# A change to a kernel

A Trainium2 kernel in raw Bass. Each change is traced through the code before it is run; then its result is given, and at the end why.

## The inputs

From the reference program:

~~~python
kernel_name = 'mk_prb_d2_jaxref_r8_28e499'
~~~

The reference program's inputs, by name, type and shape:

~~~text
L0_attn_x: float32 [32, 256, 128]
L0_attn_rms_w: float32 [128]
L0_attn_in_proj: float32 [128, 512]
L0_attn_conv_w: float32 [256, 4]
L0_attn_conv_b: float32 [256]
L0_attn_x_proj: float32 [256, 40]
L0_attn_dt_w: float32 [8, 256]
L0_attn_dt_b: float32 [256]
L0_attn_A_log: float32 [256, 16]
L0_attn_D: float32 [256]
L0_attn_out_proj: float32 [256, 128]
L0_ffn_Wr: float32 [128, 8]
L0_ffn_br: float32 [8]
L0_ffn_W1: float32 [8, 128, 512]
L0_ffn_b1: float32 [8, 512]
L0_ffn_W2: float32 [8, 512, 128]
L0_ffn_b2: float32 [8, 128]
L1_attn_Wq_down: float32 [128, 1024]
L1_attn_Wk_down: float32 [128, 1024]
L1_attn_Wv_down: float32 [128, 1024]
L1_attn_Wq_up_c: float32 [64, 4]
L1_attn_Wq_up_e: float32 [64, 4]
L1_attn_Wk_up_c: float32 [64, 4]
L1_attn_Wk_up_e: float32 [64, 4]
L1_attn_Wv_up: float32 [64, 8]
L1_attn_Wc: float32 [128, 128]
L1_ffn_wg: float32 [128, 128]
L1_ffn_we: float32 [128, 128, 128]
~~~

## The kernel

This version passes the check below. Parts that the changes do not touch are left out, as marked.

~~~python
from contextlib import ExitStack
import numpy as np
import concourse.bass as bass
from concourse import mybir
F32 = mybir.dt.float32
BF16 = mybir.dt.bfloat16
ALU = mybir.AluOpType
ACT = mybir.ActivationFunctionType
AX = mybir.AxisListType
P = 128
NTOK = 32 * 256
NT = NTOK // P
D = 128
L = 256
EPS = 1e-5
T0 = 512
J0 = T0 // P
IT0 = NTOK // T0
HALF = 2
S = 16
RANK = 8
E0 = 8
FB = 4
# ... lines 24 to 27 left out
        self.sem, self.per = sem, per
    def at(self, c, k):
        return c * self.per + (2 * self.per + k)
def layer0(nc, ctx, t, dram, b_d):
    def sb(name, shape, dt=F32):
        return ctx.enter_context(nc.sbuf_tensor(name, shape, dt))
    def signal(name, per):
# ... lines 35 to 42 stand in the diff
    A = sb("A", [P, HALF, S]); Dp = sb("Dp", [P, HALF]); outproj = sb("outproj", [P, HALF, D])
# ... lines 44 to 50 stand in the diff
    hi = sb("hi", [3 * S, T0], BF16); rest = sb("rest", [3 * S, T0]); mid = sb("mid", [3 * S, T0], BF16)
    dtB = sb("dtB", [P, T0])
# ... lines 53 to 61 left out
    hT = sb("hT", [P, 2, FB, T0])
    dA = ctx.enter_context(nc.psum_tensor("dA", [P, HALF, T0], F32))
    UP = [ctx.enter_context(nc.psum_tensor(f"UP{i}", [P, 512], F32)) for i in range(2)]
    DN = ctx.enter_context(nc.psum_tensor("DN", [P, 512], F32))
    Cp = [ctx.enter_context(nc.psum_tensor(f"Cp{i}", [P, 512], F32)) for i in range(2)]
    FRO = ctx.enter_context(nc.psum_tensor("FRO", [P, 512], F32))
# ... lines 68 to 72 left out
    hi_done = signal("hi_done", 1); mid_done = signal("mid_done", 1); sp_done = signal("sp_done", 3)
    relu_done = signal("relu_done", E0 * FB); da_ready = signal("da_ready", 2 * S)
    conv_step = signal("conv_step", 8); gate_step = signal("gate_step", 15); z_done = signal("z_done", 2)
    xi_done = signal("xi_done", 1); rest_done = signal("rest_done", 1); cc_done = signal("cc_done", 1)
# ... lines 77 to 87 stand in the diff
        (rmsw[:], dram["L0_attn_rms_w"].rearrange("(p a) -> p a", a=1)),
        (inproj[:], dram["L0_attn_in_proj"]),
        (ident[:], dram["c_ident"]), (identb[:], dram["c_identb"]), (sel[:].rearrange("p a b -> p (a b)"), dram["c_sel"]),
        (tri8[:], dram["c_tri8"]), (split[:], dram["c_split"]),
        (convw[:], dram["L0_attn_conv_w"].rearrange("(h p) k -> p h k", p=P)),
        (convb[:], dram["L0_attn_conv_b"].rearrange("(h p) -> p h", p=P)),
        (dtb[:], dram["L0_attn_dt_b"].rearrange("(h p) -> p h", p=P)),
        (dtw[DT_AT:DT_AT + RANK, :], dram["L0_attn_dt_w"]),
        (A[:], dram["L0_attn_A_log"].rearrange("(h p) s -> p h s", p=P)),
        (Dp[:], dram["L0_attn_D"].rearrange("(h p) -> p h", p=P)),
# ... lines 98 to 115 stand in the diff
            fore(s, 1, 1)
        with eng.Fori(0, IT0 // 2 - 1) as i:
            for k in range(2):
                it, par = i * 2 + (1 + k), 1 - k
                for s in range(S):
                    slot(s, it, par)
                    fore(s, it + 1, 1 - par)
        for s in range(S):
            slot(s, IT0 - 1, 1, final=True)
        end(IT0 - 1, 1)
# ... lines 126 to 138 stand in the diff
            src = b_d[par if k < S // 2 else 1 - par]
            if k == S // 2:
                sp.wait_ge(b_stored.sem, b_stored.at(it + 1, 16))
                sp.sem_inc(sp_paced, 1)
            sp.wait_ge(dbx_ready.sem, dbx_ready.at(it, 2 * k - 2))
            pair = 2 * k % S
            sp.dma_start(Bs[:, k % 2], src[pair:pair + 2, :].unsqueeze(0).to_broadcast([P, 2, T0])).then_inc(b_loaded[k % 2].sem, 16)
        def slot(s, it, par, first=False, final=False):
            if s % 2 == 1 and not (final and s + 3 >= S):
                load_b((s + 3) // 2, it, par)
        def fore(s, n, q):
            if s == 9:
                sp.wait_ge(dt_copied.sem, dt_copied.at(n, 1))
                sp.dma_start(b_d[q], dtB[B_AT:B_AT + S, :]).then_inc(b_stored.sem, 16)
        def start():
# ... lines 154 to 166 stand in the diff
                pe.wait_ge(xT_copied.sem, xT_copied.at(it + 1, 1))
            for f in blocks:
                k = e * FB + f
                pe.wait_ge(relu_done.sem, relu_done.at(it, k - 1))
                nc.tensor.matmul(UP[k % 2][:], W1[:, e % E0, f * P:(f + 1) * P], xnT[:, q, :], start=True, stop=True).then_inc(upf.sem, 1)
        def down(e, it, tiles):
            if tiles[0] == 0:
                pe.wait_ge(relu_done.sem, relu_done.at(it, (e + 1) * FB))
                pe.wait_ge(acc_done.sem, acc_done.at(it, e))
# ... lines 176 to 181 left out
        def output(it, par, last_one=False):
            if not last_one:
                pe.wait_ge(gT_copied.sem, gT_copied.at(it + 1, 1))
            pe.wait_ge(yz_done.sem, yz_done.at(it, 1))
            for j in range(J0):
                nc.tensor.matmul(FRO[:, j * P:(j + 1) * P], gT[:, par, :], b2[:, j, :], start=True, stop=False)
                for h in range(HALF):
                    last = nc.tensor.matmul(FRO[:, j * P:(j + 1) * P], y[:, par, h, j * P:(j + 1) * P], outproj[:, h, :],
                                            start=False, stop=(h == 1))
            last.then_inc(outf.sem, 1)
        def make_c(s, it, par):
            q = par if s < S else 1 - par
            if s == S:
                pe.wait_ge(cc_done.sem, cc_done.at(it + 1, 1))
# ... lines 196 to 201 stand in the diff
            more_up = not (final and s == S - 2)
            if s % 2 == 1:
                down(s // 2, it, range(0, 2))
            elif more_up:
# ... lines 206 to 214 left out
        def fore(s, n, q):
            if s == 1:
                pe.wait_ge(xn_ready.sem, xn_ready.at(n, 2))
                pe.wait_ge(gT_copied.sem, gT_copied.at(n - 1, 1))
                pe.wait_ge(x_done.sem, x_done.at(n - 2, 1))
# ... lines 220 to 256 left out
                nc.tensor.matmul(FRO[:], dtw[DT_AT:DT_AT + RANK, h * P:(h + 1) * P], dtB[DT_AT:DT_AT + RANK, :], start=True, stop=True).then_inc(front.sem, 1)
            elif s == 11:
# ... lines 259 to 276 stand in the diff
                act.wait_ge(delta_done.sem, delta_done.at(it + 1, 1))
            act.wait_ge(scan_done.sem, scan_done.at(it, s))
            for h in range(HALF):
                nc.scalar.activation(dA[:, h, :].rearrange("p (b l) -> p b l", l=L)[:, :, 1:L],
                                     delta[:, q, h, :].rearrange("p (b l) -> p b l", l=L)[:, :, 1:L],
                                     ACT.Exp, scale=A[:, h, s % S:s % S + 1]).then_inc(da_ready.sem, 1)
        def relus(e, it, blocks):
            for f in blocks:
                k = e * FB + f
                act.wait_ge(upf.sem, upf.at(it, k + 1))
                if f == 0:
                    act.wait_ge(downf.sem, downf.at(it, e - 1))
# ... lines 289 to 294 stand in the diff
            if ups:
                relus(s // 2 + 1, it, range(0, 2))
# ... lines 297 to 300 left out
        def fore(s, n, q):
            if s == 2:
                act.wait_ge(upf.sem, upf.at(n - 2, E0 * FB))
                act.wait_ge(front.sem, front.at(n, 1))
                nc.scalar.copy(xnT[:, q, :], FRO[:]).then_inc(xT_copied.sem, 1)
            elif s == 3:
                act.wait_ge(front.sem, front.at(n, 2))
                nc.scalar.copy(xrT[:], FRO[:]).then_inc(xT_copied.sem, 1)
# ... lines 309 to 320 left out
            elif s == 9:
                act.wait_ge(front.sem, front.at(n, 8))
                act.wait_ge(b_stored.sem, b_stored.at(n - 1, 16))
                nc.scalar.copy(dtB[B_AT:DT_AT + RANK, :], FRO[B_AT:DT_AT + RANK, :]).then_inc(dt_copied.sem, 1)
                nc.scalar.copy(hi[:], FRO[0:3 * S, :]).then_inc(hi_done.sem, 1)
            elif s == 10:
                act.wait_ge(rest_done.sem, rest_done.at(n, 1))
                act.wait_ge(cc_done.sem, cc_done.at(n - 1, 1))
                nc.scalar.copy(mid[:], rest[:]).then_inc(mid_done.sem, 1)
            elif s == 12:
                act.wait_ge(outf.sem, outf.at(n - 2, 1))
                act.wait_ge(front.sem, front.at(n, 11))
                nc.scalar.copy(gT[:, q, :], FRO[0:J0 * E0, 0:P]).then_inc(gT_copied.sem, 1)
                act.wait_ge(u_done.sem, u_done.at(n, 2))
                nc.scalar.activation(soft[:], u[:], ACT.Abs).then_inc(sp_done.sem, 1)
                act.wait_ge(sp_done.sem, sp_done.at(n, 1))
                nc.scalar.activation(soft[:], soft[:], ACT.Exp, scale=-1.0).then_inc(sp_done.sem, 1)
# ... lines 338 to 349 stand in the diff
        def make_dbx(s, it, par):
# ... lines 351 to 355 left out
            pool.wait_ge(scan_done.sem, scan_done.at(it, s - 1))
            nc.gpsimd.tensor_tensor(dBx[:, s % 2], dx[:, q], Bs[:, k % 2, s % 2, :].unsqueeze(1).to_broadcast([P, HALF, T0]),
                                    ALU.mult).then_inc(dbx_ready.sem, 1)
        def slot(s, it, par, first=False, final=False):
            if not (final and s + 1 >= S):
                make_dbx(s + 1, it, par)
        def fore(s, n, q):
            def wide(v):
# ... lines 364 to 369 stand in the diff
                pool.wait_ge(xn_ready.sem, xn_ready.at(n, 1))
                nc.gpsimd.tensor_tensor(XN[:], XR[:], wide(rstd), ALU.mult).then_inc(xn_ready.sem, 1)
            elif s == 1:
                pool.wait_ge(xn_ready.sem, xn_ready.at(n, 2))
                nc.gpsimd.tensor_tensor(XR[:], XN[:], wide(rrms), ALU.mult).then_inc(xn_ready.sem, 1)
            elif s == 2:
                pool.wait_ge(x_done.sem, x_done.at(n - 2, 1))
                pool.sem_inc(paced, 1)
# ... lines 378 to 386 left out
        pipeline(fore, lambda: make_dbx(S, -1, 1), slot, lambda it, par: None, pool)
# ... lines 388 to 405 stand in the diff
        nc.vector.tensor_scalar(convb[:], convb[:], 0.5, None, ALU.mult)
# ... lines 407 to 410 left out
        def add(s, it, par):
            if s == 0:
                dve.wait_ge(y_init.sem, y_init.at(it, 1))
            dve.wait_ge(prod_done.sem, prod_done.at(it, s + 1))
            dve.wait_ge(add_done.sem, add_done.at(it, s))
            nc.vector.tensor_tensor(y[:, par], y[:, par], H[:, s % 2], ALU.add).then_inc(add_done.sem, 1)
        def close(it, par):
            add(S - 1, it, par)
            dve.wait_ge(add_done.sem, add_done.at(it, S))
            nc.vector.tensor_tensor(y[:, par], y[:, par], zs[:, par], ALU.mult).then_inc(yz_done.sem, 1)
        def store(it, par):
            dve.wait_ge(outf.sem, outf.at(it, 1))
# ... lines 423 to 428 stand in the diff
            if e == 0:
                dve.wait_ge(xn_ready.sem, xn_ready.at(it, 4))
            for j in range(J0):
                last = nc.vector.scalar_tensor_tensor(FF[:, par, j, :], DN[:, j * P:(j + 1) * P], gate[:, par, j, e:e + 1],
                                                      FF[:, par, j, :], ALU.mult, ALU.add)
            last.then_inc(acc_done.sem, 1)
        def slot(s, it, par, first=False, final=False):
            dve.wait_ge(da_ready.sem, da_ready.at(it, 2 * s + 2))
            dve.wait_ge(dbx_ready.sem, dbx_ready.at(it, s + 1))
            dve.wait_ge(add_done.sem, add_done.at(it, s - 1))
            nc.vector.tensor_tensor_scan(H[:, s % 2].rearrange("p h t -> p (h t)"), dA[:].rearrange("p h t -> p (h t)"),
                                         dBx[:, s % 2].rearrange("p h t -> p (h t)"), 0.0, ALU.mult, ALU.add).then_inc(scan_done.sem, 1)
# ... lines 441 to 449 left out
            dve.wait_ge(scan_done.sem, scan_done.at(it, s + 1))
            dve.wait_ge(cready.sem, cready.at(it, s + 1))
            nc.vector.tensor_tensor(H[:, s % 2], H[:, s % 2], Cp[s % 2][:].unsqueeze(1).to_broadcast([P, HALF, T0]), ALU.mult).then_inc(prod_done.sem, 1)
        def end(it, par):
# ... lines 454 to 463 left out
        def fore(s, n, q):
# ... lines 465 to 469 left out
            if s == 4 or s == 6:
                b = (s - 4) // 2
                dve.wait_ge(front.sem, front.at(n, 3 + 2 * b))
                src, dst = seqs(FRO[:]), seqs(xch[:, b, :])
# ... lines 474 to 488 left out
            elif s == 8:
# ... lines 490 to 493 left out
                nc.vector.tensor_tensor(lg[:], lg[:], over(g4[:, 0, :]), ALU.subtract).then_inc(gate_step.sem, 1)
            elif s == 9:
# ... lines 496 to 503 left out
                tri = tri8[:].rearrange("p (e o) -> p e o", o=E0).unsqueeze(1).to_broadcast([P, J0, E0, E0])
# ... lines 505 to 519 left out
            elif s == 12:
# ... lines 521 to 523 left out
                nc.vector.scalar_tensor_tensor(soft[:], one_w[:], -1.0, soft[:], ALU.add, ALU.subtract).then_inc(log_step.sem, 1)
                dve.wait_ge(log_step.sem, log_step.at(n, 2))
                nc.vector.scalar_tensor_tensor(u[:], u[:], 0.0, soft[:], ALU.max, ALU.subtract).then_inc(log_step.sem, 1)
            elif s == 13:
                dve.wait_ge(sp_done.sem, sp_done.at(n, 3))
                nc.vector.scalar_tensor_tensor(lnw[:], one_w[:], 1.0, lnw[:], ALU.is_gt, ALU.mult).then_inc(log_step.sem, 1)
# ... lines 530 to 537 stand in the diff
GROUPS = 4
HG = HEADS // GROUPS
TERMS = ((0, 0), (0, 1), (0, 2), (1, 0), (1, 1), (2, 0))
KQ = len(TERMS) * DH
# ... lines 542 to 577 stand in the diff
    def signal(name, per):
        return Signal(ctx.enter_context(nc.semaphore(name)), per)
    def sem(name):
# ... lines 581 to 590 stand in the diff
    XN = sb("XN2", [P, 2, J1, D]); XM = sb("XM2", [P, J1, D]); xnT = sb("xnT2", [P, L])
    t1 = sb("t1", [P, 2, L]); t2 = sb("t2", [P, 2, L]); QK = sb("QK", [P, 2, L]); R1 = sb("R1", [P, 2, L])
    SPL = sb("SPL", [P, 3, 2, L], BF16)
# ... lines 594 to 596 left out
    PT = sb("PT", [P, 2, 1536])
# ... lines 598 to 603 left out
    SS = [ctx.enter_context(nc.psum_tensor(f"SS{i}", [P, 1536], F32)) for i in range(2)]
# ... lines 605 to 613 left out
    top = signal("top", 4); rope = signal("rope", 2); route = signal("route", 13); max_done = signal("max_done", 8)
    nm_step = signal("nm_step", 4); epi = signal("epi", 4); x_upd = signal("x_upd", 1)
    xn_ready = signal("xn_ready1", 2); rest = signal("rest1", 3); v_placed = signal("v_placed", 1)
# ... lines 617 to 641 stand in the diff
        def do(piece, *args):
            if piece is not None:
                piece(*args)
        def step(c, par, normed=True, fronted=True, passed1=True, passed2=True, closed=True):
# ... lines 646 to 695 left out
        step(NSEQ - 1, 1, normed=False, fronted=False, passed1=False)
# ... lines 697 to 703 stand in the diff
        sp.wait_ge(stat_step, 1)
        sp.sem_inc(xn_stored.sem, 32)
        sp.sem_inc(parts_out.sem, 32)
        for half in range(2):
            sp.sem_inc(parts_in[half].sem, 2 * 16 * 12)
        sp.sem_inc(nm_out.sem, 32)
        sp.sem_inc(nm_in.sem, 32)
        def norm(c, par):
            sp.wait_ge(xn_ready.sem, xn_ready.at(c, 2))
            sp.dma_start(xn_d.rearrange("(i p) d -> p i d", p=P)[:, bass.ds(c * J1, J1), :], XN[:, par]).then_inc(xn_stored.sem, 16)
            sp.dma_start(WE[:, bass.ds(c * (E1 // NSEQ), E1 // NSEQ), :],
                         dram["L1_ffn_we"].rearrange("e d f -> d e f")[:, bass.ds(c * (E1 // NSEQ), E1 // NSEQ), :]).then_inc(we_loaded, 16)
            sp.dma_start(y_d.rearrange("(p c r) d -> p c (r d)", p=P, c=NSEQ)[:, bass.ds(c, 1), :],
                         zeros[:].unsqueeze(1)).then_inc(yzero, 16)
        def load(half, c, par):
            sp.wait_ge(p2.sem, p2.at(c - 2, 2 * half + 2))
            heads = slice(half * HEADS // 2, (half + 1) * HEADS // 2)
            src = parts_d[par].rearrange("(h d) (r q t) -> d r q h t", d=DH, r=3, q=2)
            for n, term in enumerate(TERMS):
                for q, dst in enumerate((QS, KS)):
                    sp.dma_start(dst[par][DH * n:DH * n + DH, heads, :], src[:, term[q], q, heads, :]).then_inc(parts_in[half].sem, 16)
# ... lines 725 to 743 left out
        schedule(sp, norm=norm, front=front, split=split, pass1=pass1, maxima=maxima)
# ... lines 745 to 747 left out
        sp.wait_ge(yzero, 16 * NSEQ)
    @block.tensor
    def _(pe):
# ... lines 751 to 768 stand in the diff
            if k == 0:
# ... lines 770 to 827 left out
        def values(g, c, par):
# ... lines 829 to 834 left out
            for j in range(HG):
                h, rows = HG * g + j, slice(32 * j, 32 * j + DH + 1)
# ... lines 837 to 884 left out
    @block.scalar
# ... lines 886 to 901 stand in the diff
        def front(k, c, par):
            if k == 0:
                act.wait_ge(fr_x.sem, fr_x.at(c, 1))
                act.wait_ge(fr_rot.sem, fr_rot.at(c - 1, 1))
                nc.scalar.copy(xnT[:], FR[:, 0:L]).then_inc(xT_done.sem, 1)
            elif k == 1:
# ... lines 908 to 910 left out
                nc.scalar.copy(VN[:, par], vg[:, :, 0, :, :]).then_inc(v_done.sem, 1)
        def split(k, c, par):
# ... lines 913 to 915 left out
            nc.scalar.copy(SPL[:, k], (QK if k == 0 else R1)[:]).then_inc(part_done.sem, 1)
        def maxima(c, par):
            act.wait_ge(fr_nm.sem, fr_nm.at(c, 1))
            act.wait_ge(nm_out.sem, nm_out.at(c - 1, 16))
            nc.scalar.copy(NMT[:], FRb[0:3 * HEADS, 0:L]).then_inc(nm_copied.sem, 1)
        def pass2(g, c, par):
            act.wait_ge(p2.sem, p2.at(c, g + 1))
            act.wait_ge(pv.sem, pv.at(c, g - 1))
            nc.scalar.activation(PT[:, g % 2, :], SS[0][:], ACT.Exp, scale=SCALE).then_inc(exp_done.sem, 1)
        def values(g, c, par):
            if g % 2 == 1:
# ... lines 927 to 929 left out
                nc.scalar.copy(OSB[:, 2 * k:2 * k + 2, :], OT[:]).then_inc(ot_copied.sem, 1)
        def epilogue(k, c, par):
            if k == 2:
                act.wait_ge(fr_y.sem, fr_y.at(c, 1))
                act.wait_ge(fr_wc.sem, fr_wc.at(c - 1, 1))
                nc.scalar.copy(yT[:], FR[:, 0:L]).then_inc(yT_done.sem, 1)
        schedule(act, front=front, split=split, maxima=maxima, pass2=pass2, values=values, epilogue=epilogue)
    @block.gpsimd
    def _(pool):
# ... lines 939 to 945 stand in the diff
        for i in range(2):
            nc.gpsimd.memset(V[i][:], 1.0).then_inc(poolset, 1)
        pool.wait_ge(stat_step, 12)
        def norm(c, par):
# ... lines 950 to 953 left out
            nc.gpsimd.tensor_tensor(XM[:], X[:, bass.ds(c * J1, J1), :], wide(mean), ALU.subtract).then_inc(xn_ready.sem, 1)
            pool.wait_ge(xn_ready.sem, xn_ready.at(c, 1))
            nc.gpsimd.tensor_tensor(XN[:, par], XM[:], wide(rstd), ALU.mult).then_inc(xn_ready.sem, 1)
        def split(k, c, par):
            if k == 0:
# ... lines 959 to 961 left out
                nc.gpsimd.tensor_tensor(R1[:], QK[:], SPL[:, 0], ALU.subtract).then_inc(rest.sem, 1)
            else:
                pool.wait_ge(part_done.sem, part_done.at(c, 2))
                nc.gpsimd.tensor_tensor(SPL[:, 2], R1[:], SPL[:, 1], ALU.subtract).then_inc(rest.sem, 1)
        def pass2(g, c, par):
            if g == 0:
                pool.wait_ge(v_done.sem, v_done.at(c, 1))
                pool.wait_ge(pv.sem, pv.at(c - 2, GROUPS))
                pool.sem_inc(pool_paced, 1)
                nc.gpsimd.tensor_copy(V[par][:, :, :, 0:DH], VN[:, par]).then_inc(v_placed.sem, 1)
        schedule(pool, norm=norm, split=split, pass2=pass2)
    @block.vector
    def _(dve):
        for s in (top, rope, route, max_done, nm_step, epi, x_upd):
            dve.sem_inc(s.sem, 2 * s.per)
        nc.vector.memset(OT[:], 0.0)
# ... lines 978 to 984 stand in the diff
            dve.wait_ge(route.sem, route.at(c, k))
        def front(k, c, par):
            fr = FR[:].rearrange("p (q t) -> p q t", q=2)
            tiles = bass.ds(c * J1, J1)
            wide = lambda v: v[:].unsqueeze(1).to_broadcast([P, 2, L])
            if k == 1:
# ... lines 991 to 993 left out
                dve.sem_inc(paced, 1)
# ... lines 995 to 997 left out
                dve.sem_inc(paced, 1)
                for j in range(J1):
                    nc.vector.max_index(ix[:, j, :], mx[:, j, :], FR[:, (2 * j + 1) * P:(2 * j + 2) * P]).then_inc(top.sem, 1)
            elif k == 2:
                dve.wait_ge(fr_qk.sem, fr_qk.at(c, 1))
                dve.wait_ge(rest.sem, rest.at(c - 1, 1))
                nc.vector.tensor_tensor(t1[:], fr, wide(cos), ALU.mult).then_inc(rope.sem, 1)
            elif k == 3:
                dve.wait_ge(fr_rot.sem, fr_rot.at(c, 1))
                nc.vector.tensor_tensor(t2[:], fr, wide(sin), ALU.mult).then_inc(rope.sem, 1)
# ... lines 1008 to 1013 left out
            elif k >= 4:
# ... lines 1015 to 1022 left out
                if j == J1 - 1:
                    nc.vector.tensor_copy(LG[:, tiles, :], mx[:, :, 0:2])
                    nc.vector.tensor_copy(LOC[:, tiles, :], loc[:]).then_inc(route.sem, 1)
        def pass1(g, c, par):
# ... lines 1027 to 1029 left out
            nc.vector.tensor_reduce(NM[:, 0, HG * g:HG * g + HG], SS[1][:, 0:512].rearrange("p (h k) -> p h k", h=HG),
                                    AX.X, ALU.max, negate=True).then_inc(max_done.sem, 1)
# ... lines 1032 to 1060 left out
def experts1(nc, ctx, t, dram, scratch, out):
    def sb(name, shape, dt=F32):
        return ctx.enter_context(nc.sbuf_tensor(name, shape, dt))
    def sem(name):
        return ctx.enter_context(nc.semaphore(name))
    X, ident, WE, carry, iota = t["X"], t["ident"], t["WE"], t["carry"], t["iota"]
# ... lines 1067 to 1235 left out
def constants():
# ... lines 1237 to 1254 left out
    cos, sin = np.ones((HEADS, DH, L), np.float32), np.zeros((HEADS, DH, L), np.float32)
# ... lines 1256 to 1259 left out
    c["c_maskq"], c["c_maskk"] = np.tile(q, (1, HG)).astype(bf16), np.tile(q.T, (1, HG)).astype(bf16)
    c["c_tri"] = np.triu(np.ones((P, P), np.float32)).astype(bf16)
    c["c_iota"] = np.tile(np.arange(P, dtype=np.float32), (P, 1))
# ... lines 1263 to 1267 left out
def build(nc, dram, out):
    def scr(name, shape, dt):
        return nc.dram_tensor(name, shape, dt, kind="Internal").ap()
    scratch = {
# ... lines 1272 to 1274 left out
        "nm": [scr(f"s_nm{i}", [3 * HEADS, L], BF16) for i in range(2)],
    }
    with ExitStack() as ctx:
# ... lines 1278 to 1284 stand in the diff
                 LG=sb("LG", [P, NT, 2]), LOC=sb("LOC", [P, NT, 2]), iota=sb("iota", [P, P]))
        with ExitStack() as c1:
            layer1(nc, c1, t, dram, scratch)
# ... lines 1288 to 1293 left out
def kernel(**inputs):
# ... lines 1295 to 1299 left out
    arrays, dram = {}, {}
    for name, a in given.items():
        arrays[f"in_{name}"] = a
        dram[name] = nc.dram_tensor(f"in_{name}", a.shape, mybir.dt.from_np(a.dtype), kind="ExternalInput").ap()
# ... lines 1304 to 1307 left out
~~~

## The check

Each version is built for the chip and then run in the instruction-level simulator with its race detector on. The run must end, and the outputs must be finite and agree with the reference within bounds. A version can fail by a data race, a semaphore race, a deadlock, NaN or inf, wrong values, a read of memory that it has not written, or a refusal by the build. The simulator fills memory that was never written with NaN and refuses most reads of bytes that still belong to an earlier tile. The race detector takes semaphore waits and drains, with what follows from them, as order. Queue order serves between TensorE's matmuls and transposes, except in the row-tile case below; on another engine it does not order a compute instruction's write after an earlier compute instruction's read, whatever the distance. It also counts as data races, when nothing orders them, two engines on one PSUM bank and 32-partition quadrant, reads included; two matmuls from different row tiles of one tiling mode into one bank and quadrant; and two Pool instructions in which different Q7 cores both read or both write the same 16 partitions, the cores being counted from each operand's start partition. A wait on an engine's compute instruction covers its earlier compute instructions. Most reads of SBUF or PSUM bytes last written under another tensor's name are refused, padding included.

## Change 1, to the kernel above

~~~diff
--- before.py
+++ after.py
@@ -35,8 +35,9 @@
         return Signal(ctx.enter_context(nc.semaphore(name)), per)
     def sem(name):
         return ctx.enter_context(nc.semaphore(name))
-    X = t["X"]
-    ident, identb = t["ident"], t["identb"]
+    XC, XT = 6, (NT - J0) // 6
+    X, stats = t["X"], t["stats"]
+    ident, identb, wvg = t["ident"], t["identb"], t["wvg"]
     inproj = sb("inproj", [P, 4 * P]); rmsw = sb("rmsw", [P, 1])
     convw = sb("convw", [P, HALF, 4]); convb = sb("convb", [P, HALF])
     xproj = sb("xproj", [P, HALF, 104]); dtw = sb("dtw", [P, HALF * P]); dtb = sb("dtb", [P, HALF])
@@ -44,7 +45,7 @@
     Wr = sb("Wr", [P, E0]); br = sb("br", [P, E0]); W1 = sb("W1", [P, E0, FB * P]); b1 = sb("b1", [P, E0, FB])
     W2 = sb("W2", [P, E0, FB, D]); b2 = sb("b2", [J0 * E0, J0, D])
     sel = sb("sel", [3 * S, S, P], BF16); tri8 = sb("tri8", [P, E0 * E0]); split = sb("split", [P, 2])
-    stats = sb("stats", [P, NT, 6]); mean = sb("mean", [P, NT]); rstd = sb("rstd", [P, NT]); rrms = sb("rrms", [P, NT])
+    mean = sb("mean", [P, NT]); rstd = sb("rstd", [P, NT]); rrms = sb("rrms", [P, NT])
     q1 = sb("q1", [P, NT]); q2 = sb("q2", [P, NT])
     XN = sb("XN", [P, J0, D]); XR = sb("XR", [P, J0, D]); xrT = sb("xrT", [P, T0])
     xch = sb("xch", [P, HALF, T0]); xi = sb("xi", [P, HALF, T0]); th = sb("th", [P, HALF, T0]); tz = sb("tz", [P, HALF, T0])
@@ -77,11 +78,12 @@
     u_done = signal("u_done", 2); log_step = signal("log_step", 4); delta_done = signal("delta_done", 1)
     scan_done = signal("scan_done", S); prod_done = signal("prod_done", S)
     add_done = signal("add_done", S); acc_done = signal("acc_done", E0); yz_done = signal("yz_done", 1)
-    x_done = signal("x_done", 1)
+    x_done = signal("x_done", 1); restat = signal("restat", 1)
     xn_ready = signal("xn_ready", 4); dbx_ready = signal("dbx_ready", S); y_init = signal("y_init", 1)
     dx_done = signal("dx_done", 1)
     b_stored = signal("b_stored", 16); b_loaded = [signal(f"b_loaded{i}", 16 * S // 4) for i in range(2)]
-    loaded = sem("loaded"); xloaded = sem("xloaded"); zeroed = sem("zeroed"); stat_step = sem("stat_step")
+    wloaded = sem("wloaded"); dloaded = sem("dloaded"); wT = sem("wT"); wTc = sem("wTc"); wE = sem("wE"); blanked = sem("blanked"); stat_step2 = sem("stat_step2")
+    root_done2 = sem("root_done2"); loaded = sem("loaded"); xloaded = [sem(f"xloaded{i}") for i in range(XC + 1)]; zeroed = sem("zeroed"); stat_step = sem("stat_step")
     root_done = sem("root_done"); prep = sem("prep"); aexp = sem("aexp"); paced = sem("paced0"); sp_paced = sem("sp_paced")
     block = ctx.enter_context(nc.Block())
     loads = [
@@ -98,18 +100,37 @@
         (outproj[:], dram["L0_attn_out_proj"].rearrange("(h p) n -> p h n", p=P)),
         (Wr[:], dram["L0_ffn_Wr"]),
         (br[:], dram["L0_ffn_br"].rearrange("(a e) -> a e", a=1).to_broadcast([P, E0])),
-        (W1[:], dram["L0_ffn_W1"].rearrange("e p f -> p e f")),
-        (b1[:], dram["L0_ffn_b1"].rearrange("e (b p) -> p e b", p=P)),
-        (W2[:].rearrange("p e b n -> p (e b) n"), dram["L0_ffn_W2"].rearrange("e (b p) n -> p (e b) n", p=P)),
     ]
     xp = dram["L0_attn_x_proj"].rearrange("(h p) n -> p h n", p=P)
     for r in range(3):
         loads.append((xproj[:, :, S * r:S * r + S], xp[:, :, RANK + S:RANK + 2 * S]))
     loads.append((xproj[:, :, B_AT:B_AT + S], xp[:, :, RANK:RANK + S]))
     loads.append((xproj[:, :, DT_AT:DT_AT + RANK], xp[:, :, 0:RANK]))
-    def pipeline(fore, start, slot, end, eng):
+    wloads = [
+        (b1[:], dram["L0_ffn_b1"].rearrange("e (b p) -> p e b", p=P)),
+        (W1[:], dram["L0_ffn_W1"].rearrange("e p f -> p e f")),
+        (W2[:].rearrange("p e b n -> p (e b) n"), dram["L0_ffn_W2"].rearrange("e (b p) n -> p (e b) n", p=P)),
+    ]
+    flat = hT[:].rearrange("p a b c -> p (a b c)")
+    WD, WDT = flat[:, 0:3 * HEADS * LAT].rearrange("p (n c) -> p n c", n=3), flat[:, 3 * HEADS * LAT:4 * HEADS * LAT]
+    BD = H[:].rearrange("p a b c -> p (a b c)")[:, 0:3 * 4 * DH].rearrange("p (n r h d) -> p n r h d", n=3, r=2, h=2)
+    dloads = [(WD[:, n, :], dram[f"L1_attn_W{k}_down"]) for n, k in enumerate("qkv")]
+    for hh in range(2):
+        rows = slice(LAT * hh, LAT * hh + LAT)
+        for n, k in enumerate("qk"):
+            c_, e_ = dram[f"L1_attn_W{k}_up_c"], dram[f"L1_attn_W{k}_up_e"]
+            dloads += [(BD[rows, n, 0, hh, 0:4], c_), (BD[rows, n, 0, hh, 4:8], e_)]
+            pair = e_.rearrange("l (i two) -> l i two", two=2)
+            dst = BD[rows, n, 1, hh, 4:8].rearrange("p (i two) -> p i two", two=2)
+            dloads += [(dst[:, :, 0:1], pair[:, :, 1:2]), (dst[:, :, 1:2], pair[:, :, 0:1])]
+        dloads += [(BD[rows, 2, 0, hh, :], dram["L1_attn_Wv_up"])]
+    FIRST, OTHERS = slice(0, J0), slice(J0, NT)
+    STATS_END = 2 * XC
+    PROJ0 = 8
+    def pipeline(fore, start, slot, end, eng, between=lambda s: None):
         for s in range(S):
             fore(s, 0, 0)
+            between(s)
         start()
         for s in range(S):
             slot(s, 0, 0, first=True)
@@ -126,13 +147,19 @@
     @block.sync
     def _(sp):
         xd = dram["L0_attn_x"].rearrange("b (j p) d -> p (b j) d", p=P)
-        for g in range(8):
-            sp.dma_start(X[:, 8 * g:8 * g + 8, :], xd[:, 8 * g:8 * g + 8, :]).then_inc(xloaded, 16)
+        sp.dma_start(X[:, 0:J0, :], xd[:, 0:J0, :]).then_inc(xloaded[0], 16)
         sp.wait_ge(zeroed, 1)
         for dst, src in loads:
             sp.dma_start(dst, src, allow_slow_non_contiguous=True).then_inc(loaded, 16)
+        for g in range(XC):
+            tiles = slice(J0 + g * XT, J0 + (g + 1) * XT)
+            sp.dma_start(X[:, tiles, :], xd[:, tiles, :]).then_inc(xloaded[g + 1], 16)
+        for dst, src in wloads:
+            sp.dma_start(dst, src, allow_slow_non_contiguous=True).then_inc(wloaded, 16)
+        for dst, src in dloads:
+            sp.dma_start(dst, src, allow_slow_non_contiguous=True).then_inc(dloaded, 16)
         for j in range(J0):
-            sp.dma_start(b2[E0 * j:E0 * j + E0, j, :], dram["L0_ffn_b2"]).then_inc(loaded, 16)
+            sp.dma_start(b2[E0 * j:E0 * j + E0, j, :], dram["L0_ffn_b2"]).then_inc(wloaded, 16)
         for s in (b_stored, *b_loaded):
             sp.sem_inc(s.sem, 2 * s.per)
         def load_b(k, it, par):
@@ -154,13 +181,27 @@
             load_b(S // 2, -1, 1)
             load_b(S // 2 + 1, -1, 1)
         pipeline(fore, start, slot, lambda it, par: None, sp)
-    LOADED = 16 * (len(loads) + J0)
+    LOADED = 16 * len(loads)
     @block.tensor
     def _(pe):
         for s in (front, upf, downf, cready, outf):
             pe.sem_inc(s.sem, 2 * s.per)
         pe.wait_ge(loaded, LOADED)
         pe.wait_ge(prep, 1)
+        def project(n, part):
+            if part == 0:
+                pe.wait_ge(dloaded, 16 * len(dloads))
+                if n:
+                    pe.wait_ge(wTc, 2 * n)
+                for b in range(8):
+                    last = nc.tensor.transpose(dA[:].rearrange("p h t -> p (h t)")[:, b * P:(b + 1) * P], WD[:, n, b * P:(b + 1) * P], ident[:])
+                last.then_inc(wT, 1)
+            else:
+                pe.wait_ge(wTc, 2 * n + 1)
+                for b in range(8):
+                    last = nc.tensor.matmul(Cp[0][:, b * 32:b * 32 + 32], WDT[:, b * P:(b + 1) * P],
+                                            BD[:, n, :, :, :].rearrange("p r h d -> p (r h d)"), start=True, stop=True)
+                last.then_inc(wE, 1)
         def up(e, it, par, blocks):
             q = par if e < E0 else 1 - par
             if e == E0 and blocks[0] == 0:
@@ -196,6 +237,7 @@
             pe.wait_ge(prod_done.sem, prod_done.at(it, s - 1))
             nc.tensor.matmul(Cp[s % 2][:], sel[:, s % S, :], CC[:, q, :], start=True, stop=True).then_inc(cready.sem, 1)
         def start():
+            pe.wait_ge(wloaded, 16 * (len(wloads) + J0))
             up(E0, -1, 1, range(FB))
             make_c(S, -1, 1)
         def slot(s, it, par, first=False, final=False):
@@ -259,18 +301,40 @@
                 pe.wait_ge(gate_step.sem, gate_step.at(n, 15))
                 pe.wait_ge(u_done.sem, u_done.at(n, 2))
                 nc.tensor.transpose(FRO[0:J0 * E0, 0:P], gate[:, q].rearrange("p j e -> p (j e)"), ident[:]).then_inc(front.sem, 1)
-        pipeline(fore, start, slot, lambda it, par: output(it, par, last_one=True), pe)
+        def between(s):
+            if PROJ0 <= s < PROJ0 + 6:
+                project((s - PROJ0) // 2, (s - PROJ0) % 2)
+        pipeline(fore, start, slot, lambda it, par: output(it, par, last_one=True), pe, between)
     @block.scalar
     def _(act):
         for s in (xT_copied, tanh_z, tanh_x, gexp, gT_copied, dt_copied, hi_done, mid_done, sp_done, relu_done, da_ready):
             act.sem_inc(s.sem, 2 * s.per)
         act.wait_ge(loaded, LOADED)
         nc.scalar.activation(A[:], A[:], ACT.Exp).then_inc(aexp, 1)
-        act.wait_ge(stat_step, 7)
-        nc.scalar.activation(stats[:, :, 0], q1[:], ACT.Sqrt).then_inc(root_done, 1)
-        act.wait_ge(stat_step, 15)
-        nc.scalar.activation(stats[:, :, 0], q2[:], ACT.Sqrt).then_inc(root_done, 1)
+        def roots(tiles, stat_step, root_done):
+            act.wait_ge(stat_step, 7)
+            nc.scalar.activation(stats[:, tiles, 0], q1[:, tiles], ACT.Sqrt).then_inc(root_done, 1)
+            act.wait_ge(stat_step, 15)
+            nc.scalar.activation(stats[:, tiles, 0], q2[:, tiles], ACT.Sqrt).then_inc(root_done, 1)
+        roots(FIRST, stat_step, root_done)
         act.wait_ge(prep, 1)
+        def project(n, part):
+            if part == 0:
+                act.wait_ge(wT, n + 1)
+                nc.scalar.copy(WDT, dA[:].rearrange("p h t -> p (h t)")).then_inc(wTc, 1)
+                return
+            act.wait_ge(wE, n + 1)
+            e = Cp[0][:, 0:256].rearrange("p (b r d) -> p b r d", r=2, d=2 * DH)
+            if n == 2:
+                nc.scalar.copy(wvg[:, 0:P].rearrange("p (b d) -> p b d", b=8), e[:, :, 0, :]).then_inc(wTc, 1)
+            else:
+                nc.scalar.copy(t["wq" if n == 0 else "wk"][:].rearrange("p (b d) -> p b d", b=8), e[:, :, 0, :])
+                nc.scalar.copy(t["wqr" if n == 0 else "wkr"][:].rearrange("p (b d) -> p b d", b=8), e[:, :, 1, :]).then_inc(wTc, 1)
+        def between(s):
+            if PROJ0 <= s < PROJ0 + 6:
+                project((s - PROJ0) // 2, (s - PROJ0) % 2)
+            if s == STATS_END:
+                roots(OTHERS, stat_step2, root_done2)
         def make_da(s, it, par):
             q = par if s < S else 1 - par
             if s == S:
@@ -289,6 +353,7 @@
                 nc.scalar.activation(hT[:, e % 2, f, :], UP[k % 2][:], ACT.Relu, bias=b1[:, e % E0, f:f + 1]).then_inc(relu_done.sem, 1)
         def start():
             relus(E0, -1, range(FB))
+            act.wait_ge(blanked, 1)
             make_da(S, -1, 1)
         def slot(s, it, par, first=False, final=False):
             ups = s % 2 == 0 and not (final and s == S - 2)
@@ -338,12 +403,13 @@
             elif s == 13:
                 act.wait_ge(log_step.sem, log_step.at(n, 2))
                 nc.scalar.activation(lnw[:], one_w[:], ACT.Ln).then_inc(sp_done.sem, 1)
-        pipeline(fore, start, slot, lambda it, par: None, act)
+        pipeline(fore, start, slot, lambda it, par: None, act, between)
     @block.gpsimd
     def _(pool):
         for s in (xn_ready, dbx_ready, y_init, dx_done):
             pool.sem_inc(s.sem, 2 * s.per)
         nc.gpsimd.memset(xproj[:], 0.0)
+        nc.gpsimd.memset(H[:, 0, 0, 0:3 * 4 * DH], 0.0)
         nc.gpsimd.memset(b2[:], 0.0).then_inc(zeroed, 1)
         pool.wait_ge(stat_step, 20)
         pool.wait_ge(prep, 1)
@@ -364,6 +430,8 @@
                 return v[:, bass.ds(n * J0, J0)].unsqueeze(2).to_broadcast([P, J0, D])
             xs = X[:, bass.ds(n * J0, J0), :]
             if s == 0:
+                if isinstance(n, int) and n == 1:
+                    pool.wait_ge(stat_step2, 20)
                 pool.wait_ge(front.sem, front.at(n - 1, 2))
                 pool.sem_inc(paced, 1)
                 nc.gpsimd.tensor_tensor(XR[:], xs, wide(mean), ALU.subtract).then_inc(xn_ready.sem, 1)
@@ -388,18 +456,36 @@
     @block.vector
     def _(dve):
         for s in (conv_step, gate_step, z_done, xi_done, rest_done, cc_done, u_done, log_step, delta_done,
-                  scan_done, prod_done, add_done, acc_done, yz_done, x_done):
+                  scan_done, prod_done, add_done, acc_done, yz_done, x_done, restat):
             dve.sem_inc(s.sem, 2 * s.per)
-        nc.vector.memset(dA[:].rearrange("p h (b l) -> p h b l", l=L)[:, :, :, 0:1], 0.0)
-        dve.wait_ge(xloaded, 16 * 8)
-        token_stats(nc, dve, X, stats, mean, rstd, q1, q2, stat_step, root_done)
-        dve.wait_ge(stat_step, 12)
-        nc.vector.tensor_tensor(q2[:], q2[:], rstd[:], ALU.mult).then_inc(stat_step, 1)
-        dve.wait_ge(stat_step, 13)
-        nc.vector.tensor_tensor(q2[:], q2[:], rstd[:], ALU.mult).then_inc(stat_step, 1)
-        dve.wait_ge(stat_step, 14)
-        nc.vector.tensor_scalar(q2[:], q2[:], EPS, None, ALU.add).then_inc(stat_step, 1)
-        inverse_root(nc, dve, rrms, q2, stats, stat_step, root_done, 15, 2)
+        def norms(tiles, stat_step, root_done):
+            token_stats(nc, dve, tiles, stats, mean, rstd, q1, q2, stat_step, root_done)
+            r, b = rstd[:, tiles], q2[:, tiles]
+            dve.wait_ge(stat_step, 12)
+            nc.vector.tensor_tensor(b, b, r, ALU.mult).then_inc(stat_step, 1)
+            dve.wait_ge(stat_step, 13)
+            nc.vector.tensor_tensor(b, b, r, ALU.mult).then_inc(stat_step, 1)
+            dve.wait_ge(stat_step, 14)
+            nc.vector.tensor_scalar(b, b, EPS, None, ALU.add).then_inc(stat_step, 1)
+            inverse_root(nc, dve, rrms[:, tiles], b, stats[:, tiles, 0], stat_step, root_done, 15, 2)
+        dve.wait_ge(xloaded[0], 16)
+        for i in range(J0):
+            last = nc.vector.bn_stats(stats[:, i, :], X[:, i, :])
+        last.then_inc(stat_step, 1)
+        norms(FIRST, stat_step, root_done)
+        def between(s):
+            if s < STATS_END:
+                if s % 2 == 0:
+                    dve.wait_ge(xloaded[1 + s // 2], 16)
+                for i in range(J0 + s * XT // 2, J0 + (s + 1) * XT // 2):
+                    last = nc.vector.bn_stats(stats[:, i, :], X[:, i, :])
+                if s == STATS_END - 1:
+                    last.then_inc(stat_step2, 1)
+            elif s == STATS_END:
+                norms(OTHERS, stat_step2, root_done2)
+            elif s == S - 1:
+                dve.wait_ge(wTc, 6)
+                nc.vector.memset(dA[:].rearrange("p h (b l) -> p h b l", l=L)[:, :, :, 0:1], 0.0).then_inc(blanked, 1)
         dve.wait_ge(loaded, LOADED)
         nc.vector.tensor_scalar(inproj[:], inproj[:], rmsw[:], None, ALU.mult)
         nc.vector.tensor_scalar(convw[:], convw[:], 0.5, None, ALU.mult)
@@ -423,6 +509,11 @@
             dve.wait_ge(acc_done.sem, acc_done.at(it, E0))
             nc.vector.tensor_tensor(X[:, bass.ds(it * J0, J0), :], FRO[:].rearrange("p (j d) -> p j d", d=D), FF[:, par],
                                     ALU.add).then_inc(x_done.sem, 1)
+            dve.wait_ge(x_done.sem, x_done.at(it, 1))
+            for j in range(J0):
+                last = nc.vector.bn_stats(stats[:, bass.ds(it * J0 + j, 1), :].rearrange("p o s -> p (o s)"),
+                                          X[:, bass.ds(it * J0 + j, 1), :].rearrange("p o d -> p (o d)"))
+            last.then_inc(restat.sem, 1)
         def accumulate(e, it, par):
             dve.wait_ge(downf.sem, downf.at(it, e + 1))
             dve.wait_ge(acc_done.sem, acc_done.at(it, e))
@@ -530,8 +621,8 @@
                 dve.wait_ge(log_step.sem, log_step.at(n, 4))
                 dve.wait_ge(da_ready.sem, da_ready.at(n - 2, 2 * S))
                 nc.vector.tensor_tensor(delta[:, q], u[:], lnw[:], ALU.add).then_inc(delta_done.sem, 1)
-        pipeline(fore, lambda: None, slot, end, dve)
-        dve.wait_ge(x_done.sem, x_done.at(IT0 - 1, 1))
+        pipeline(fore, lambda: None, slot, end, dve, between)
+        dve.wait_ge(restat.sem, restat.at(IT0 - 1, 1))
 J1 = L // P
 NSEQ = NTOK // L
 HEADS, LAT, DH = 16, 64, 8
@@ -542,36 +633,34 @@
 SCALE = 1.0 / float(np.sqrt(DH))
 E1, CAP = 128, 32
 NSLOT = E1 * CAP
-def token_stats(nc, dve, X, stats, mean, rstd, q1, q2, stat_step, root_done):
-    for i in range(NT):
-        last = nc.vector.bn_stats(stats[:, i, :], X[:, i, :])
-    last.then_inc(stat_step, 1)
+def token_stats(nc, dve, tiles, stats, mean, rstd, q1, q2, stat_step, root_done):
     dve.wait_ge(stat_step, 1)
-    me, mo = stats[:, :, 1], stats[:, :, 4]
-    nc.vector.tensor_tensor(q1[:], me, mo, ALU.subtract).then_inc(stat_step, 1)
-    nc.vector.tensor_tensor(mean[:], me, mo, ALU.add)
-    nc.vector.tensor_tensor(rstd[:], stats[:, :, 2], stats[:, :, 5], ALU.add).then_inc(stat_step, 1)
+    me, mo = stats[:, tiles, 1], stats[:, tiles, 4]
+    m, r, a, b = mean[:, tiles], rstd[:, tiles], q1[:, tiles], q2[:, tiles]
+    nc.vector.tensor_tensor(a, me, mo, ALU.subtract).then_inc(stat_step, 1)
+    nc.vector.tensor_tensor(m, me, mo, ALU.add)
+    nc.vector.tensor_tensor(r, stats[:, tiles, 2], stats[:, tiles, 5], ALU.add).then_inc(stat_step, 1)
     dve.wait_ge(stat_step, 3)
-    nc.vector.tensor_tensor(q2[:], q1[:], q1[:], ALU.mult)
-    nc.vector.tensor_scalar(mean[:], mean[:], 0.5, None, ALU.mult).then_inc(stat_step, 1)
+    nc.vector.tensor_tensor(b, a, a, ALU.mult)
+    nc.vector.tensor_scalar(m, m, 0.5, None, ALU.mult).then_inc(stat_step, 1)
     dve.wait_ge(stat_step, 4)
-    nc.vector.tensor_scalar(q2[:], q2[:], 0.25, None, ALU.mult).then_inc(stat_step, 1)
+    nc.vector.tensor_scalar(b, b, 0.25, None, ALU.mult).then_inc(stat_step, 1)
     dve.wait_ge(stat_step, 5)
-    nc.vector.scalar_tensor_tensor(q2[:], rstd[:], 1.0 / D, q2[:], ALU.mult, ALU.add).then_inc(stat_step, 1)
+    nc.vector.scalar_tensor_tensor(b, r, 1.0 / D, b, ALU.mult, ALU.add).then_inc(stat_step, 1)
     dve.wait_ge(stat_step, 6)
-    nc.vector.tensor_scalar(q1[:], q2[:], EPS, None, ALU.add).then_inc(stat_step, 1)
-    inverse_root(nc, dve, rstd, q1, stats, stat_step, root_done, 7, 1)
+    nc.vector.tensor_scalar(a, b, EPS, None, ALU.add).then_inc(stat_step, 1)
+    inverse_root(nc, dve, r, a, stats[:, tiles, 0], stat_step, root_done, 7, 1)
 def inverse_root(nc, dve, out, v, root, stat_step, root_done, k, r):
     dve.wait_ge(root_done, r)
-    nc.vector.reciprocal(out[:], root[:, :, 0]).then_inc(stat_step, 1)
+    nc.vector.reciprocal(out, root).then_inc(stat_step, 1)
     dve.wait_ge(stat_step, k + 1)
-    nc.vector.tensor_tensor(root[:, :, 0], out[:], out[:], ALU.mult).then_inc(stat_step, 1)
+    nc.vector.tensor_tensor(root, out, out, ALU.mult).then_inc(stat_step, 1)
     dve.wait_ge(stat_step, k + 2)
-    nc.vector.tensor_tensor(root[:, :, 0], root[:, :, 0], v[:], ALU.mult).then_inc(stat_step, 1)
+    nc.vector.tensor_tensor(root, root, v, ALU.mult).then_inc(stat_step, 1)
     dve.wait_ge(stat_step, k + 3)
-    nc.vector.tensor_scalar(root[:, :, 0], root[:, :, 0], -0.5, 1.5, ALU.mult, ALU.add).then_inc(stat_step, 1)
+    nc.vector.tensor_scalar(root, root, -0.5, 1.5, ALU.mult, ALU.add).then_inc(stat_step, 1)
     dve.wait_ge(stat_step, k + 4)
-    nc.vector.tensor_tensor(out[:], out[:], root[:, :, 0], ALU.mult).then_inc(stat_step, 1)
+    nc.vector.tensor_tensor(out, out, root, ALU.mult).then_inc(stat_step, 1)
 def layer1(nc, ctx, t, dram, scratch):
     def sb(name, shape, dt=F32):
         return ctx.enter_context(nc.sbuf_tensor(name, shape, dt))
@@ -581,10 +670,10 @@
         return ctx.enter_context(nc.semaphore(name))
     X, ident, identb, WE, carry = t["X"], t["ident"], t["identb"], t["WE"], t["carry"]
     EF, EU, LG, LOC, iota = t["EF"], t["EU"], t["LG"], t["LOC"], t["iota"]
-    stats = sb("stats1", [P, NT, 6]); mean = sb("mean1", [P, NT]); rstd = sb("rstd1", [P, NT])
+    stats, wq, wk, wqr, wkr, wvg = (t[n] for n in ("stats", "wq", "wk", "wqr", "wkr", "wvg"))
+    mean = sb("mean1", [P, NT]); rstd = sb("rstd1", [P, NT])
     q1 = sb("q11", [P, NT]); q2 = sb("q21", [P, NT])
-    wq = sb("wq", [P, P]); wk = sb("wk", [P, P]); wqr = sb("wqr", [P, P]); wkr = sb("wkr", [P, P])
-    wvg = sb("wvg", [P, 2 * P]); wc = sb("wc", [P, D])
+    wc = sb("wc", [P, D])
     cos = sb("cos", [P, L]); sin = sb("sin", [P, L])
     maskq = sb("maskq", [P, HG, P], BF16); maskk = sb("maskk", [P, HG, P], BF16)
     tri = sb("tri", [P, P], BF16); ones = sb("ones", [P, P], BF16)
@@ -617,25 +706,12 @@
     xn_stored = signal("xn_stored", 16); parts_out = signal("parts_out", 16); parts_in = [signal(f"parts_in{i}", 16 * 12) for i in range(2)]
     nm_out = signal("nm_out", 16); nm_in = signal("nm_in", 16)
     loaded = sem("loaded1"); stat_step = sem("stat_step1"); root_done = sem("root_done1"); we_loaded = sem("we_loaded")
-    wT = sem("wT"); wTc = sem("wTc"); wE = sem("wE"); cleared = sem("cleared"); yzero = sem("yzero")
+    yzero = sem("yzero")
     poolset = sem("poolset"); paced = sem("paced"); pool_paced = sem("pool_paced")
-    down = {n: dram[f"L1_attn_W{n}_down"] for n in "qkv"}
-    WD = sb("WD", [P, 3, HEADS * LAT]); BD = sb("BD", [P, 3, 2, 2, DH])
-    WDT = PT[:, 0, 0:8 * P]
     block = ctx.enter_context(nc.Block())
-    loads = [(WD[:, n, :], down[k]) for n, k in enumerate("qkv")]
-    for hh in range(2):
-        rows = slice(LAT * hh, LAT * hh + LAT)
-        for n, k in enumerate("qk"):
-            c_, e_ = dram[f"L1_attn_W{k}_up_c"], dram[f"L1_attn_W{k}_up_e"]
-            loads += [(BD[rows, n, 0, hh, 0:4], c_), (BD[rows, n, 0, hh, 4:8], e_)]
-            pair = e_.rearrange("l (i two) -> l i two", two=2)
-            dst = BD[rows, n, 1, hh, 4:8].rearrange("p (i two) -> p i two", two=2)
-            loads += [(dst[:, :, 0:1], pair[:, :, 1:2]), (dst[:, :, 1:2], pair[:, :, 0:1])]
-        loads += [(BD[rows, 2, 0, hh, :], dram["L1_attn_Wv_up"])]
-    loads += [(wvg[:, P:], dram["L1_ffn_wg"]), (wc[:], dram["L1_attn_Wc"]), (cos[:], dram["c_cos"]), (sin[:], dram["c_sin"]),
-              (maskq[:].rearrange("p a b -> p (a b)"), dram["c_maskq"]), (maskk[:].rearrange("p a b -> p (a b)"), dram["c_maskk"]),
-              (tri[:], dram["c_tri"]), (iota[:], dram["c_iota"])]
+    loads = [(wvg[:, P:], dram["L1_ffn_wg"]), (wc[:], dram["L1_attn_Wc"]), (cos[:], dram["c_cos"]), (sin[:], dram["c_sin"]),
+             (maskq[:].rearrange("p a b -> p (a b)"), dram["c_maskq"]), (maskk[:].rearrange("p a b -> p (a b)"), dram["c_maskk"]),
+             (tri[:], dram["c_tri"]), (iota[:], dram["c_iota"])]
     LOADED = 16 * len(loads)
     parts_d, nm_d, xn_d, y_d = scratch["parts"], scratch["nm"], scratch["xn"], scratch["y"]
     def schedule(eng, norm=None, front=None, split=None, pass1=None, maxima=None, pass2=None, values=None, epilogue=None):
@@ -697,7 +773,6 @@
         step(NSEQ, 0, normed=False, fronted=False, passed1=False, passed2=False)
     @block.sync
     def _(sp):
-        sp.wait_ge(cleared, 1)
         for dst, src in loads:
             sp.dma_start(dst, src, allow_slow_non_contiguous=True).then_inc(loaded, 16)
         sp.wait_ge(poolset, 2)
@@ -751,18 +826,6 @@
         for s in (fr_x, fr_vg, fr_qk, fr_rot, fr_route, fr_nm, fr_o, fr_y, fr_wc, p1, p2, pv):
             pe.sem_inc(s.sem, 2 * s.per)
         pe.wait_ge(loaded, LOADED)
-        for n in range(3):
-            if n:
-                pe.wait_ge(wTc, 2 * n)
-            for b in range(8):
-                last = nc.tensor.transpose(SS[0][:, b * P:(b + 1) * P], WD[:, n, b * P:(b + 1) * P], ident[:])
-            last.then_inc(wT, 1)
-            pe.wait_ge(wTc, 2 * n + 1)
-            for b in range(8):
-                last = nc.tensor.matmul(SS[1][:, b * 32:b * 32 + 32], WDT[:, b * P:(b + 1) * P],
-                                        BD[:, n, :, :, :].rearrange("p r h d -> p (r h d)"), start=True, stop=True)
-            last.then_inc(wE, 1)
-        pe.wait_ge(wTc, 6)
         pe.wait_ge(poolset, 2)
         pe.wait_ge(stat_step, 1)
         def front(k, c, par):
@@ -886,16 +949,6 @@
     def _(act):
         for s in (xT_done, v_done, part_done, nm_copied, exp_done, ot_copied, yT_done):
             act.sem_inc(s.sem, 2 * s.per)
-        for n in range(3):
-            act.wait_ge(wT, n + 1)
-            nc.scalar.copy(WDT, SS[0][:, 0:1024]).then_inc(wTc, 1)
-            act.wait_ge(wE, n + 1)
-            e = SS[1][:, 0:256].rearrange("p (b r d) -> p b r d", r=2, d=2 * DH)
-            if n == 2:
-                nc.scalar.copy(wvg[:, 0:P].rearrange("p (b d) -> p b d", b=8), e[:, :, 0, :]).then_inc(wTc, 1)
-            else:
-                nc.scalar.copy((wq, wk)[n][:].rearrange("p (b d) -> p b d", b=8), e[:, :, 0, :])
-                nc.scalar.copy((wqr, wkr)[n][:].rearrange("p (b d) -> p b d", b=8), e[:, :, 1, :]).then_inc(wTc, 1)
         act.wait_ge(poolset, 2)
         act.wait_ge(stat_step, 7)
         nc.scalar.activation(stats[:, :, 0], q1[:], ACT.Sqrt).then_inc(root_done, 1)
@@ -939,7 +992,6 @@
         pool.sem_inc(xn_ready.sem, 2 * xn_ready.per)
         pool.sem_inc(rest.sem, 2 * rest.per)
         pool.sem_inc(v_placed.sem, 2)
-        nc.gpsimd.memset(BD[:], 0.0).then_inc(cleared, 1)
         nc.gpsimd.memset(zeros[:], 0.0)
         nc.gpsimd.memset(ones[:], 1.0)
         nc.gpsimd.memset(carry[:], 0.0)
@@ -978,7 +1030,8 @@
         nc.vector.memset(NMS[:], 0.0)
         for i in range(2):
             nc.vector.memset(KS[i][32:64], 1.0)
-        token_stats(nc, dve, X, stats, mean, rstd, q1, q2, stat_step, root_done)
+        dve.sem_inc(stat_step, 1)
+        token_stats(nc, dve, slice(0, NT), stats, mean, rstd, q1, q2, stat_step, root_done)
         dve.wait_ge(poolset, 2)
         def step(ins, c, k):
             ins.then_inc(route.sem, 1)
@@ -1278,7 +1331,10 @@
         def sb(name, shape, dt=F32):
             return ctx.enter_context(nc.sbuf_tensor(name, shape, dt))
         U32 = mybir.dt.uint32
-        t = {"X": sb("X", [P, NT, D]), "ident": sb("ident", [P, P]), "identb": sb("identb", [P, P], BF16)}
+        t = {"X": sb("X", [P, NT, D]), "ident": sb("ident", [P, P]), "identb": sb("identb", [P, P], BF16),
+             "stats": sb("stats", [P, NT, 6]), "wvg": sb("wvg", [P, 2 * P])}
+        for name in ("wq", "wk", "wqr", "wkr"):
+            t[name] = sb(name, [P, P])
         with ExitStack() as c0:
             layer0(nc, c0, t, dram, scratch["b"])
         t.update(WE=sb("WE", [P, E1, D]), carry=sb("carry", [P, 2, P]), EF=sb("EF", [P, NT, 2]), EU=sb("EU", [P, NT, 2], U32),
~~~

### Trace

1. Hunks in order.
   - Layer 0 takes `stats`, `wvg` and `wq/wk/wqr/wkr` from `t`, with XC=6 and XT=(64-4)/6=10.
   - New semaphores: `restat`, `wloaded`, `dloaded`, `wT`, `wTc`, `wE`, `blanked`, `stat_step2`, `root_done2`, and seven `xloaded`.
   - Loads split into `loads`, `wloads` and `dloads`. WD and WDT alias `hT`; BD aliases the first 96 floats of `H`. `pipeline` gains `between`.
   - SP reorders its DMAs. PE and ACT get `project` at s=8..13, through `dA` and `Cp[0]`. ACT gets a second `roots` at s=12.
   - Pool clears part of `H` and waits `stat_step2` at n=1.
   - DVE splits the statistics, moves the `dA` memset to s=15, and adds `bn_stats` in `store`.
   - `token_stats` and `inverse_root` take slices. Layer 1 loses its projection and the `cleared` wait, and does `dve.sem_inc(stat_step, 1)`.

2. Aliases. `hT` has 2*4*512=4096 floats per partition. WD takes 0:3072 and WDT 3072:4096, an exact fit. BD needs 3*2*2*8=96, as `H[:, 0, 0, 0:3 * 4 * DH]` clears. The DMAs into BD follow `sp.wait_ge(zeroed, 1)`, whose increment is on the Pool memset after the `H` memset, and that wait covers earlier Pool instructions. Unloaded off-diagonal entries, and n=2 with r=1, are therefore zero rather than unwritten. Both tensors keep one name. `dloads` holds 3+2*(2*4+1)=21 DMAs, and PE waits for all of them.

3. Projection handshake. n=0: PE transposes into `dA` (1024 fp32, two banks, each 128-column output inside one), wT=1; ACT waits 1 and writes WDT, wTc=1; PE waits `2 * n + 1`=1 and writes `Cp[0]`, wE=1; ACT copies out, wTc=2. n=1 starts at wTc 2 and waits 3; n=2 waits 4 and 5; the final value is 6. Rewriting WDT for n=1 follows wT=2, which follows wTc=2 and hence wE=1, so the earlier matmuls have read it. Each matmul uses `start=True` and nothing accumulates, so clearing the bank's bits loses nothing.

4. After n=2, can PE's `make_c(S, -1, 1)` overwrite `Cp[0]` while ACT still copies to `wvg`? PE never waits wTc 6. But `up(E0, -1, 1, range(FB))` comes first, with k=32..35 and waits `relu_done.at(-1, k-1)` of 63, 64, 65, 66 against an initial 64. The third needs the first relu, which ACT issues after the `wvg` copy, and that wait covers the copy. Ordered before `make_c`.

5. `dA` and `H` reuse. DVE at s=15 waits `wTc` 6, so ACT's last `dA` read is complete before the memset. ACT waits `blanked` before `make_da`. DVE's scan waits `da_ready`, covering its own memset through ACT. The scan's write to `H` likewise follows PE's BD reads. ACT relus write `hT` after ACT has waited wE=3, which covers PE's reads of WD and WDT. Left-out `fore` lines could touch these buffers; the printed ones use `FRO`.

6. Deadlock? ACT between(8) needs PE between(8); PE between(9) needs ACT between(8); ACT between(9) needs PE between(9). The visible front dependencies go forward: ACT fore(9) wants `front` 8, and PE's `s == 11` wants gate 15 and u_done 2. At s=12 ACT fore(12) finishes sp_done 2, then takes wT 3, then waits `stat_step2` 7. DVE fore(12) consumes sp values and enters `norms`, which waits `root_done2`. ACT has no further need of DVE fore(13) there. DVE fore(13) needs ACT fore(13), which follows `roots`, already served by DVE between(12). DVE between(15) needs ACT between(13). The printed waits form no cycle.

7. Statistics counts. `bn_stats` gives 1; the slice steps give 2..7; the first inverse root 8..12; `norms` 13..15; the second root 16..20. ACT waits 7 and 15, Pool 20. Groups: s=0 waits `xloaded[1]` and covers tiles 4..8; s=1 9..13; s=11 59..63. All 60 are covered, with the increment on the last. Pool at n=1 waits `stat_step2` 20, before the loop's n from 2 upward; that also orders its X reads after the DMAs. FIRST and OTHERS use disjoint columns.

8. `store` writes X and waits `x_done.at(it, 1)` before the new `bn_stats`, closing the Vector read-after-write that the Trainium skill warns is stale without a semaphore. Its writes to `stats` follow old reads of column 0 by the final root multiply, which increments to 20. Pool waits that count, then raises `xn_ready`, and DVE waits `xn_ready` at 4 in `accumulate` (n=1 for tiles 4..7). `restat` starts at 2 and ends at 18, which is `restat.at(15, 1)`.

9. Moved weights. `b1` is read by ACT, which waits only `LOADED`; each relu waits `upf`, and PE raised that after `wloaded` 16*7. W1, W2 and `b2` are read by PE after the same wait. Left-out preparation lines on DVE (407-410) are not judged.

10. Layer 1: `dve.sem_inc(stat_step, 1)` is a sequencer operation and does not prove that the memsets of `NMS`, `KS` and `OT` landed, as the earlier `bn_stats` increment did. The Trainium skill's PSUM page says such increments can fire while engine work is in flight. Does PE or SP now overtake them? SP's DMAs write `KS` rows 0..47, overlapping the memset's 32:64. But SP's `norm` waits `xn_ready.at(c, 2)`; Pool raised that after `stat_step` 12, a DVE completion later than the memsets. The loaded parts themselves also come from DVE's rope. PE's operands descend from Pool's XN, so the same chain precedes its use; PE's exact line is left out. DVE's own first read of `stats` follows layer 0's `restat` wait.

11. Removed layer-1 waits: `cleared` guarded BD, now gone; `wTc` 6 guarded `SS`, no longer used there for the projection, and ACT's copies into the weights, now made in layer 0. `wvg[:, P:]` is loaded while `wvg[:, 0:P]` was written in layer 0; the halves are disjoint and PE waits `loaded`. The module globals HEADS, LAT and DH exist when `layer0` is called.

12. Space. Layer 0 grows by wvg 1024 + four matrices 2048 = 3072 bytes per partition; `stats` only moves. The total cannot be formed because declarations are left out. Operands are legal: Pool touches SBUF only, and ACT reads PSUM into SBUF.

13. Weighing. No certain failure emerged. The riskiest new access is `make_c` over `Cp[0]` after the last projection copy, closed by `pe.wait_ge(relu_done.sem, relu_done.at(it, k - 1))` at f=2; next is the weaker `stat_step` increment, closed through `xn_ready`. Residual risk lies in layer 0's space and unseen lines. The forecast is a pass.

Verdict before the run: it passes the check (chance of passing: 82 in 100).

### Result

The version passed the check.

## Why change 1 passed

A near version failed with a data race:

~~~text
PsumBankConflict: PSUM bank conflict (core 0): Activation WRITE(dA) and the earlier DVE WRITE(dA) both use PSUM bank 0, partitions 0-31, and nothing orders them: the earlier instruction is DVE instruction #148 and engine Activation is only synchronized with DVE instructions through #147.
Prior Instruction I-3451 : DVE Memset wait:S[wTc]>=6 out=[dt.float32@dA_set:[[1024, 128], [256, 4]]] mode=Const constant=0 
Current Instruction I-1872 : ACT Activation wait:S[scan_done]>=32 out=[dt.float32@dA_set+1:[[1024, 128], [256, 2], [1, 255]]] in=[dt.float32@delta_set+1:[[2048, 128], [256, 2], [1, 255]], 0, dt.float32@A_set:[[32, 128], [1, 1]], 0] func=ActivationFunctionType.Exp  update:S[da_ready]++1
~~~

From that version to this one:

~~~diff
--- before.py
+++ after.py
@@ -83,5 +83,5 @@
     dx_done = signal("dx_done", 1)
     b_stored = signal("b_stored", 16); b_loaded = [signal(f"b_loaded{i}", 16 * S // 4) for i in range(2)]
-    wloaded = sem("wloaded"); dloaded = sem("dloaded"); wT = sem("wT"); wTc = sem("wTc"); wE = sem("wE"); stat_step2 = sem("stat_step2")
+    wloaded = sem("wloaded"); dloaded = sem("dloaded"); wT = sem("wT"); wTc = sem("wTc"); wE = sem("wE"); blanked = sem("blanked"); stat_step2 = sem("stat_step2")
     root_done2 = sem("root_done2"); loaded = sem("loaded"); xloaded = [sem(f"xloaded{i}") for i in range(XC + 1)]; zeroed = sem("zeroed"); stat_step = sem("stat_step")
     root_done = sem("root_done"); prep = sem("prep"); aexp = sem("aexp"); paced = sem("paced0"); sp_paced = sem("sp_paced")
@@ -354,4 +354,5 @@
         def start():
             relus(E0, -1, range(FB))
+            act.wait_ge(blanked, 1)
             make_da(S, -1, 1)
         def slot(s, it, par, first=False, final=False):
@@ -485,5 +486,5 @@
             elif s == S - 1:
                 dve.wait_ge(wTc, 6)
-                nc.vector.memset(dA[:].rearrange("p h (b l) -> p h b l", l=L)[:, :, :, 0:1], 0.0)
+                nc.vector.memset(dA[:].rearrange("p h (b l) -> p h b l", l=L)[:, :, :, 0:1], 0.0).then_inc(blanked, 1)
         dve.wait_ge(loaded, LOADED)
         nc.vector.tensor_scalar(inproj[:], inproj[:], rmsw[:], None, ALU.mult)
~~~

The easiest place to break is the moved DVE memset of `dA`. At s = 15 DVE executes `dve.wait_ge(wTc, 6)` and zeroes columns 0 and 256 of each half, while ACT next writes `dA` with `Exp` in `make_da(S, -1, 1)`.

Without a new signal nothing puts ACT after that memset. ACT's wait on `scan_done` is `at(-1, 16)` = -16 + 32 + 16 = 32, and DVE's opening `sem_inc` already supplies 32. Its wait on `delta_done` is met by DVE's `fore(13)`, earlier in program order than the memset.

The near version's message shows this: the prior instruction is the Memset I-3451 with `wait:S[wTc]>=6`, the current one is the Exp I-1872 with `wait:S[scan_done]>=32`, and ACT is synchronized "only" through DVE #147 while the memset is #148. The two write different columns, but share bank 0, partitions 0-31.

This version adds `.then_inc(blanked, 1)` to the memset and `act.wait_ge(blanked, 1)` before `make_da`. The deciding rule comes from the message and the check's text: two engines on one PSUM bank and quadrant must be ordered. The Trainium skill's PSUM page states the same collision for the chip; no chip run is shown.

The trace in hindsight. The forecast was right. Step 5 decided it: "ACT waits `blanked` before `make_da`" is the line the near version lacked. Step 13 named `make_c` over `Cp[0]` as the riskiest access instead. That concern is closed as step 4 says: the waits are 63, 64, 65, 66 against an initial 64, so f = 2 needs the first relu.

Recounted: 21 `dloads`, 60 remaining tiles, 3072 bytes of growth, `restat` 18.

The pass settles, for the check, the space doubt of step 12, the left-out preparation lines of step 9 and the unseen `fore` lines of steps 5 and 6. Step 10's PE order also rested on a left-out line.

To carry over. When an initializing memset of a PSUM buffer is moved later, past the waits that used to follow it, check that the next engine on that bank is still ordered after it, for example by a wait for an increment on the memset or on a later compute instruction of its engine, and compute whether its existing waits are already met by starting values or earlier instructions.
